# Edge phase: the index-load semaphore step and the gather queue's wait values rescaled to share one loop counter

A Trainium2 kernel in raw Bass, reviewed for correctness before it was run.

## The reference

~~~python
import numpy as np
import jax
import jax.numpy as jnp
def _softmax(x, axis=-1):
    return jax.nn.softmax(x, axis=axis)
def _gelu(x):
    return jax.nn.gelu(x, approximate=True)
def _silu(x):
    return jax.nn.silu(x)
def _sigmoid(x):
    return jax.nn.sigmoid(x)
def _layernorm(x, axis=-1, eps=1e-05):
    m = jnp.mean(x, axis=axis, keepdims=True)
    v = jnp.var(x, axis=axis, keepdims=True)
    return (x - m) / jnp.sqrt(v + eps)
def _scatter_add(tgt, idx, src, axis=0):
    return tgt.at[idx].add(src)
def _segment_sum(src, seg, n):
    return jax.ops.segment_sum(src, seg, n)
kernel_name = 'mk_gnn_resnorm_d2_gnn_r8_d7928c'
def setup_inputs(seed: int=0):
    np.random.seed(seed)
    _w = jnp.asarray
    def _rec_inputs():
        import jax
        import jax.numpy as jnp
        _gk = jax.random.key(seed)
        x = -0.0004287 + 1 * jax.random.normal(jax.random.fold_in(_gk, 1), (6250, 160), jnp.float32)
        src = jax.random.randint(jax.random.fold_in(_gk, 2), (200000,), 0, 6250, jnp.int32)
        dst = jnp.minimum((6250 * jax.random.uniform(jax.random.fold_in(_gk, 3), (200000,)) ** 2.0).astype(jnp.int32), 49999)
        _o = jnp.argsort(dst, stable=True)
        src = src[_o]
        dst = dst[_o]
        edge_attr_10 = jax.random.uniform(jax.random.fold_in(_gk, 12), (200000, 10), jnp.float32, 0.0, 1)
        edge_attr_4 = 0.000486536 + 0.999406 * jax.random.normal(jax.random.fold_in(_gk, 13), (200000, 4), jnp.float32)
        edge_attr_64 = 0.000127647 + 1.00004 * jax.random.normal(jax.random.fold_in(_gk, 14), (200000, 64), jnp.float32)
        node_vec1 = -0.00786984 + 0.999612 * jax.random.normal(jax.random.fold_in(_gk, 15), (6250, 1), jnp.float32)
        node_vec1_n2 = -0.00786984 + 0.999612 * jax.random.normal(jax.random.fold_in(_gk, 16), (6250, 1), jnp.float32)
        node_vec1_n3 = -0.00786984 + 0.999612 * jax.random.normal(jax.random.fold_in(_gk, 17), (6250, 1), jnp.float32)
        return (x, src, dst, edge_attr_10, edge_attr_4, edge_attr_64, node_vec1, node_vec1_n2, node_vec1_n3)
    x, src, dst, edge_attr_10, edge_attr_4, edge_attr_64, node_vec1, node_vec1_n2, node_vec1_n3 = _rec_inputs()
    def _L0_gnn_setup():
        import jax, jax.numpy as jnp
        import numpy as np
        N = 3125
        E = 50000
        S = 64
        V = 32
        NB = 10
        H = 100
        WN = 192
        MID = 96
        NUM_NEIGHBORS = 16.0
        C_S = float(np.sin(np.pi / 8.0))
        C_X = float(np.cos(np.pi / 8.0))
        SQRT3 = float(np.sqrt(3.0))
        def fctp_scalar_attr(xs, xv, attr, Ws, Wv):
            s = xs * attr @ Ws
            v = jnp.einsum('nuc,uo->noc', xv * attr[:, :, None], Wv)
            return (s, v)
        key = jax.random.key(seed)
        k = jax.random.split(key, 24)
        def w(i, shape):
            return jax.random.normal(k[i], shape, jnp.float32) / np.sqrt(float(shape[0]))
        return {'node_input': jax.random.normal(k[0], (N, S + 3 * V), jnp.float32), 'node_attr': jax.random.normal(k[1], (N, 1), jnp.float32), 'node_crystal_attr': jax.random.normal(k[2], (N, 1), jnp.float32), 'sym_mask': jax.random.normal(k[3], (N, 1), jnp.float32), 'edge_attr': jax.random.normal(k[4], (E, 4), jnp.float32), 'edge_length_embedded': jax.random.uniform(k[5], (E, NB), dtype=jnp.float32), 'edge_src': jax.random.randint(k[6], (E,), 0, N), 'edge_dst': jax.random.randint(k[7], (E,), 0, N), 'Ws_sc_a': w(8, (S, S)), 'Wv_sc_a': w(9, (V, V)), 'Ws_sc_c': w(10, (S, S)), 'Wv_sc_c': w(11, (V, V)), 'Ws_l1_a': w(12, (S, S)), 'Wv_l1_a': w(13, (V, V)), 'Ws_l1_c': w(14, (S, S)), 'Wv_l1_c': w(15, (V, V)), 'W_fc1': w(16, (NB, H)), 'W_fc2': w(17, (H, WN)), 'Ws_l2_a': w(18, (MID, MID)), 'Wv_l2_a': w(19, (MID, MID)), 'Ws_l2_c': w(20, (MID, MID)), 'Wv_l2_c': w(21, (MID, MID)), 'Ws_l3': w(22, (MID, S)), 'Wv_l3': w(23, (MID, V))}
    _L0_gnn_all = _L0_gnn_setup()
    _L0_gnn_in = {k: v for k, v in _L0_gnn_all.items() if k in ('Ws_sc_a', 'Wv_sc_a', 'Ws_sc_c', 'Wv_sc_c', 'Ws_l1_a', 'Wv_l1_a', 'Ws_l1_c', 'Wv_l1_c', 'W_fc1', 'W_fc2', 'Ws_l2_a', 'Wv_l2_a', 'Ws_l2_c', 'Wv_l2_c', 'Ws_l3', 'Wv_l3')}
    del _L0_gnn_all
    def _L1_gnn_setup():
        import jax, jax.numpy as jnp
        import numpy as np
        N, E = (5000, 80000)
        S_IN, V_IN = (64, 32)
        S_MID, V_MID = (96, 128)
        S_OUT, V_OUT = (96, 32)
        R = 64
        FC_HID = 64
        W_NUMEL = 64 + 64 + 32 + 32 + 32
        NUM_NEIGHBORS = 16.0
        def _inv(d):
            return 1.0 / jnp.sqrt(jnp.float32(d))
        def _forward(node_features, node_attr, edge_attr, edge_scalars, lin1_ws, lin1_wv, fc_w1, fc_w2, sc_ws, sc_wv, lin2_ws, lin2_wv, edge_src, edge_dst):
            n = node_features.shape[0]
            s = node_features[:, :S_IN]
            v = node_features[:, S_IN:].reshape(n, V_IN, 3)
            a = node_attr
            sc_s = s @ sc_ws * a * _inv(S_IN)
            sc_v = jnp.einsum('nci,cd->ndi', v, sc_wv) * a[:, :, None] * _inv(V_IN)
            h_s = s @ lin1_ws * a * _inv(S_IN)
            h_v = jnp.einsum('nci,cd->ndi', v, lin1_wv) * a[:, :, None] * _inv(V_IN)
            hid = jax.nn.silu(edge_scalars @ fc_w1 * _inv(R))
            w = hid @ fc_w2 * _inv(FC_HID)
            w1, w2, w3, w4, w5 = jnp.split(w, [64, 128, 160, 192], axis=-1)
            es = h_s[edge_src]
            ev = h_v[edge_src]
            e0 = edge_attr[:, :1]
            e1 = edge_attr[:, 1:4]
            m_s1 = w1 * es * e0
            m_s2 = w4 * jnp.einsum('eci,ei->ec', ev, e1) * _inv(3)
            m_v1 = (w2 * es)[:, :, None] * e1[:, None, :]
            m_v2 = w3[:, :, None] * ev * e0[:, :, None]
            m_v3 = w5[:, :, None] * jnp.cross(ev, e1[:, None, :]) * _inv(2)
            mid_s = jnp.concatenate([m_s1, m_s2], axis=-1)
            mid_v = jnp.concatenate([m_v1, m_v2, m_v3], axis=1)
            inv_nn = 1.0 / jnp.sqrt(jnp.float32(NUM_NEIGHBORS))
            agg_s = jax.ops.segment_sum(mid_s, edge_dst, num_segments=n) * inv_nn
            agg_v = jax.ops.segment_sum(mid_v, edge_dst, num_segments=n) * inv_nn
            o_s = agg_s @ lin2_ws * a * _inv(S_MID)
            o_v = jnp.einsum('nci,cd->ndi', agg_v, lin2_wv) * a[:, :, None] * _inv(V_MID)
            pre_s = sc_s + o_s
            pre_v = sc_v + o_v
            scalars = jax.nn.silu(pre_s[:, :64])
            gates = jax.nn.sigmoid(pre_s[:, 64:96])
            gated = gates[:, :, None] * pre_v
            return jnp.concatenate([scalars, gated.reshape(n, 3 * V_OUT)], axis=-1)
        key = jax.random.key(seed)
        ks = jax.random.split(key, 13)
        return {'node_features': jax.random.normal(ks[0], (N, S_IN + 3 * V_IN), jnp.float32), 'node_attr': jnp.ones((N, 1), jnp.float32), 'edge_src': jax.random.randint(ks[1], (E,), 0, N), 'edge_dst': jax.random.randint(ks[2], (E,), 0, N), 'edge_attr': jax.random.normal(ks[3], (E, 4), jnp.float32), 'edge_scalars': jax.random.normal(ks[4], (E, R), jnp.float32), 'lin1_ws': jax.random.normal(ks[5], (S_IN, S_IN), jnp.float32), 'lin1_wv': jax.random.normal(ks[6], (V_IN, V_IN), jnp.float32), 'fc_w1': jax.random.normal(ks[7], (R, FC_HID), jnp.float32), 'fc_w2': jax.random.normal(ks[8], (FC_HID, W_NUMEL), jnp.float32), 'sc_ws': jax.random.normal(ks[9], (S_IN, S_OUT), jnp.float32), 'sc_wv': jax.random.normal(ks[10], (V_IN, V_OUT), jnp.float32), 'lin2_ws': jax.random.normal(ks[11], (S_MID, S_OUT), jnp.float32), 'lin2_wv': jax.random.normal(ks[12], (V_MID, V_OUT), jnp.float32)}
    _L1_gnn_all = _L1_gnn_setup()
    _L1_gnn_in = {k: v for k, v in _L1_gnn_all.items() if k in ('lin1_ws', 'lin1_wv', 'fc_w1', 'fc_w2', 'sc_ws', 'sc_wv', 'lin2_ws', 'lin2_wv')}
    del _L1_gnn_all
    return {'x': x, 'src': src, 'dst': dst, 'edge_attr_10': edge_attr_10, 'edge_attr_4': edge_attr_4, 'edge_attr_64': edge_attr_64, 'node_vec1': node_vec1, 'node_vec1_n2': node_vec1_n2, 'node_vec1_n3': node_vec1_n3, 'L0_gnn_Ws_sc_a': _L0_gnn_in['Ws_sc_a'], 'L0_gnn_Wv_sc_a': _L0_gnn_in['Wv_sc_a'], 'L0_gnn_Ws_sc_c': _L0_gnn_in['Ws_sc_c'], 'L0_gnn_Wv_sc_c': _L0_gnn_in['Wv_sc_c'], 'L0_gnn_Ws_l1_a': _L0_gnn_in['Ws_l1_a'], 'L0_gnn_Wv_l1_a': _L0_gnn_in['Wv_l1_a'], 'L0_gnn_Ws_l1_c': _L0_gnn_in['Ws_l1_c'], 'L0_gnn_Wv_l1_c': _L0_gnn_in['Wv_l1_c'], 'L0_gnn_W_fc1': _L0_gnn_in['W_fc1'], 'L0_gnn_W_fc2': _L0_gnn_in['W_fc2'], 'L0_gnn_Ws_l2_a': _L0_gnn_in['Ws_l2_a'], 'L0_gnn_Wv_l2_a': _L0_gnn_in['Wv_l2_a'], 'L0_gnn_Ws_l2_c': _L0_gnn_in['Ws_l2_c'], 'L0_gnn_Wv_l2_c': _L0_gnn_in['Wv_l2_c'], 'L0_gnn_Ws_l3': _L0_gnn_in['Ws_l3'], 'L0_gnn_Wv_l3': _L0_gnn_in['Wv_l3'], 'L1_gnn_lin1_ws': _L1_gnn_in['lin1_ws'], 'L1_gnn_lin1_wv': _L1_gnn_in['lin1_wv'], 'L1_gnn_fc_w1': _L1_gnn_in['fc_w1'], 'L1_gnn_fc_w2': _L1_gnn_in['fc_w2'], 'L1_gnn_sc_ws': _L1_gnn_in['sc_ws'], 'L1_gnn_sc_wv': _L1_gnn_in['sc_wv'], 'L1_gnn_lin2_ws': _L1_gnn_in['lin2_ws'], 'L1_gnn_lin2_wv': _L1_gnn_in['lin2_wv']}
def reference(x, src, dst, edge_attr_10, edge_attr_4, edge_attr_64, node_vec1, node_vec1_n2, node_vec1_n3, L0_gnn_Ws_sc_a, L0_gnn_Wv_sc_a, L0_gnn_Ws_sc_c, L0_gnn_Wv_sc_c, L0_gnn_Ws_l1_a, L0_gnn_Wv_l1_a, L0_gnn_Ws_l1_c, L0_gnn_Wv_l1_c, L0_gnn_W_fc1, L0_gnn_W_fc2, L0_gnn_Ws_l2_a, L0_gnn_Wv_l2_a, L0_gnn_Ws_l2_c, L0_gnn_Wv_l2_c, L0_gnn_Ws_l3, L0_gnn_Wv_l3, L1_gnn_lin1_ws, L1_gnn_lin1_wv, L1_gnn_fc_w1, L1_gnn_fc_w2, L1_gnn_sc_ws, L1_gnn_sc_wv, L1_gnn_lin2_ws, L1_gnn_lin2_wv):
    import jax
    import jax.numpy as jnp
    def _L0_gnn_ref(node_input, node_attr, node_crystal_attr, sym_mask, edge_attr, edge_length_embedded, edge_src, edge_dst, Ws_sc_a, Wv_sc_a, Ws_sc_c, Wv_sc_c, Ws_l1_a, Wv_l1_a, Ws_l1_c, Wv_l1_c, W_fc1, W_fc2, Ws_l2_a, Wv_l2_a, Ws_l2_c, Wv_l2_c, Ws_l3, Wv_l3):
        import jax, jax.numpy as jnp
        import numpy as np
        N = 3125
        E = 50000
        S = 64
        V = 32
        NB = 10
        H = 100
        WN = 192
        MID = 96
        NUM_NEIGHBORS = 16.0
        C_S = float(np.sin(np.pi / 8.0))
        C_X = float(np.cos(np.pi / 8.0))
        SQRT3 = float(np.sqrt(3.0))
        def fctp_scalar_attr(xs, xv, attr, Ws, Wv):
            s = xs * attr @ Ws
            v = jnp.einsum('nuc,uo->noc', xv * attr[:, :, None], Wv)
            return (s, v)
        n = node_input.shape[0]
        xs = node_input[:, :S]
        xv = node_input[:, S:].reshape(n, V, 3)
        ssa, sva = fctp_scalar_attr(xs, xv, node_attr, Ws_sc_a, Wv_sc_a)
        ssc, svc = fctp_scalar_attr(xs, xv, node_crystal_attr, Ws_sc_c, Wv_sc_c)
        s_s, s_v = (ssa + ssc, sva + svc)
        l1a_s, l1a_v = fctp_scalar_attr(xs, xv, node_attr, Ws_l1_a, Wv_l1_a)
        l1c_s, l1c_v = fctp_scalar_attr(xs, xv, node_crystal_attr, Ws_l1_c, Wv_l1_c)
        x1s, x1v = (l1a_s + l1c_s, l1a_v + l1c_v)
        weight = jax.nn.silu(edge_length_embedded @ W_fc1) @ W_fc2
        w0 = weight[:, :S]
        w1 = weight[:, S:2 * S]
        w2 = weight[:, 2 * S:2 * S + V]
        w3 = weight[:, 2 * S + V:]
        gs = x1s[edge_src]
        gv = x1v[edge_src]
        e_s = edge_attr[:, :1]
        e_v = edge_attr[:, 1:]
        mid0a = w0 * gs * e_s
        mid0b = w3 * (jnp.einsum('euc,ec->eu', gv, e_v) / SQRT3)
        mid1a = w1[:, :, None] * gs[:, :, None] * e_v[:, None, :]
        mid1b = w2[:, :, None] * gv * e_s[:, :, None]
        edge_feat = jnp.concatenate([mid0a, mid0b, mid1a.reshape(-1, 3 * S), mid1b.reshape(-1, 3 * V)], axis=-1)
        agg = jax.ops.segment_sum(edge_feat, edge_dst, num_segments=n) / np.sqrt(NUM_NEIGHBORS)
        m_s = agg[:, :MID]
        m_v = agg[:, MID:].reshape(n, MID, 3)
        l2a_s, l2a_v = fctp_scalar_attr(m_s, m_v, node_attr, Ws_l2_a, Wv_l2_a)
        l2c_s, l2c_v = fctp_scalar_attr(m_s, m_v, node_crystal_attr, Ws_l2_c, Wv_l2_c)
        m_s, m_v = (l2a_s + l2c_s, l2a_v + l2c_v)
        o_s, o_v = fctp_scalar_attr(m_s, m_v, sym_mask, Ws_l3, Wv_l3)
        out_s = C_S * s_s + C_X * o_s
        out_v = C_S * s_v + C_X * o_v
        return jnp.concatenate([out_s, out_v.reshape(n, 3 * V)], axis=-1)
    def _L1_gnn_ref(node_features, node_attr, edge_src, edge_dst, edge_attr, edge_scalars, lin1_ws, lin1_wv, fc_w1, fc_w2, sc_ws, sc_wv, lin2_ws, lin2_wv):
        import jax, jax.numpy as jnp
        import numpy as np
        N, E = (5000, 80000)
        S_IN, V_IN = (64, 32)
        S_MID, V_MID = (96, 128)
        S_OUT, V_OUT = (96, 32)
        R = 64
        FC_HID = 64
        W_NUMEL = 64 + 64 + 32 + 32 + 32
        NUM_NEIGHBORS = 16.0
        def _inv(d):
            return 1.0 / jnp.sqrt(jnp.float32(d))
        def _forward(node_features, node_attr, edge_attr, edge_scalars, lin1_ws, lin1_wv, fc_w1, fc_w2, sc_ws, sc_wv, lin2_ws, lin2_wv, edge_src, edge_dst):
            n = node_features.shape[0]
            s = node_features[:, :S_IN]
            v = node_features[:, S_IN:].reshape(n, V_IN, 3)
            a = node_attr
            sc_s = s @ sc_ws * a * _inv(S_IN)
            sc_v = jnp.einsum('nci,cd->ndi', v, sc_wv) * a[:, :, None] * _inv(V_IN)
            h_s = s @ lin1_ws * a * _inv(S_IN)
            h_v = jnp.einsum('nci,cd->ndi', v, lin1_wv) * a[:, :, None] * _inv(V_IN)
            hid = jax.nn.silu(edge_scalars @ fc_w1 * _inv(R))
            w = hid @ fc_w2 * _inv(FC_HID)
            w1, w2, w3, w4, w5 = jnp.split(w, [64, 128, 160, 192], axis=-1)
            es = h_s[edge_src]
            ev = h_v[edge_src]
            e0 = edge_attr[:, :1]
            e1 = edge_attr[:, 1:4]
            m_s1 = w1 * es * e0
            m_s2 = w4 * jnp.einsum('eci,ei->ec', ev, e1) * _inv(3)
            m_v1 = (w2 * es)[:, :, None] * e1[:, None, :]
            m_v2 = w3[:, :, None] * ev * e0[:, :, None]
            m_v3 = w5[:, :, None] * jnp.cross(ev, e1[:, None, :]) * _inv(2)
            mid_s = jnp.concatenate([m_s1, m_s2], axis=-1)
            mid_v = jnp.concatenate([m_v1, m_v2, m_v3], axis=1)
            inv_nn = 1.0 / jnp.sqrt(jnp.float32(NUM_NEIGHBORS))
            agg_s = jax.ops.segment_sum(mid_s, edge_dst, num_segments=n) * inv_nn
            agg_v = jax.ops.segment_sum(mid_v, edge_dst, num_segments=n) * inv_nn
            o_s = agg_s @ lin2_ws * a * _inv(S_MID)
            o_v = jnp.einsum('nci,cd->ndi', agg_v, lin2_wv) * a[:, :, None] * _inv(V_MID)
            pre_s = sc_s + o_s
            pre_v = sc_v + o_v
            scalars = jax.nn.silu(pre_s[:, :64])
            gates = jax.nn.sigmoid(pre_s[:, 64:96])
            gated = gates[:, :, None] * pre_v
            return jnp.concatenate([scalars, gated.reshape(n, 3 * V_OUT)], axis=-1)
        return _forward(node_features, node_attr, edge_attr, edge_scalars, lin1_ws, lin1_wv, fc_w1, fc_w2, sc_ws, sc_wv, lin2_ws, lin2_wv, edge_src, edge_dst)
    x = _layernorm(x + _L0_gnn_ref(x, node_vec1, node_vec1_n2, node_vec1_n3, edge_attr_4, edge_attr_10, src, dst, L0_gnn_Ws_sc_a, L0_gnn_Wv_sc_a, L0_gnn_Ws_sc_c, L0_gnn_Wv_sc_c, L0_gnn_Ws_l1_a, L0_gnn_Wv_l1_a, L0_gnn_Ws_l1_c, L0_gnn_Wv_l1_c, L0_gnn_W_fc1, L0_gnn_W_fc2, L0_gnn_Ws_l2_a, L0_gnn_Wv_l2_a, L0_gnn_Ws_l2_c, L0_gnn_Wv_l2_c, L0_gnn_Ws_l3, L0_gnn_Wv_l3), axis=-1)
    x = _layernorm(x + _L1_gnn_ref(x, node_vec1, src, dst, edge_attr_4, edge_attr_64, L1_gnn_lin1_ws, L1_gnn_lin1_wv, L1_gnn_fc_w1, L1_gnn_fc_w2, L1_gnn_sc_ws, L1_gnn_sc_wv, L1_gnn_lin2_ws, L1_gnn_lin2_wv), axis=-1)
    return x
_drawn_inputs = setup_inputs
def setup_inputs(seed=0):
    import zlib
    import numpy as np
    out = dict(_drawn_inputs(seed))
    spreads = {}
    factors = {}
    for name, (base, spread) in spreads.items():
        noise = np.random.default_rng([zlib.crc32(name.encode()), seed]).standard_normal(out[name].shape)
        drawn = base * np.exp(spread * noise) if base else spread * noise
        out[name] = jnp.asarray(drawn.astype(out[name].dtype))
    for name, factor in factors.items():
        out[name] = (out[name] * factor).astype(out[name].dtype)
    return out
~~~

## The kernel before

This version passed the check below.

Parts that the change does not touch are left out, as marked.

~~~python
from contextlib import ExitStack
import numpy as np
import concourse.bass as bass
from concourse import mybir
F32 = mybir.dt.float32
I32 = mybir.dt.int32
ALU = mybir.AluOpType
ACT = mybir.ActivationFunctionType
P = 128
NODES, EDGES = 6250, 200000
S, V = 64, 32
V3 = 3 * V
D = V3 + S
NB0, H0 = 10, 100
NB1, H1 = 64, 64
MID = 96
S1 = 96
TPU, UPB = 5, 2
NBODY = 5
NT = TPU * UPB * NBODY
NPAD = NT * P
assert NPAD > NODES and (TPU * UPB) % 2 == 0
TPG = 4
GE = TPG * P
GPB = 4
BODIES = -(-EDGES // (GE * GPB))
G = BODIES * GPB
EPAD = G * GE
T = G * TPG
WIN = 40
assert WIN == 40 and all(((n >> 3) * 205) >> 10 == n // WIN for n in range(NPAD))
SUMW = NPAD + WIN
GQ = 4
GP = G // GQ
assert GP * GQ == G and GP <= P
TAB = 4
EXTRA_BITS = 8
assert NPAD // WIN - 1 < 1 << EXTRA_BITS
WPITCH = 256
WARM_UP = 5
HALF = NT // 2
GAP, ROW = 82, 164
MEAN, VAR = 80, 81
AHEAD = 2
STEP = 2 * TPG
INDEX_BUFFERS = 4
assert BODIES % 2 == 0 and NT % 2 == 0 and INDEX_BUFFERS == 4
GATHERED = 16 * TPG
C_S, C_X = float(np.sin(np.pi / 8)), float(np.cos(np.pi / 8))
INV_NN = 0.25
EPS = 1e-5
R3, R2 = 1 / float(np.sqrt(3)), 1 / float(np.sqrt(2))
class Layer:
    def __init__(self, index):
        self.index = index
        self.wn = 192 if index == 0 else 256
        self.used = 320 if index == 0 else 512
        self.act_scales = 3 if index == 0 else 4
        self.tiles_per_product = 1 if index == 0 else 2
        self.kin = NB0 if index == 0 else 2 * NB1
        self.hid = H0 if index == 0 else 2 * H1
        self.group_cols = GE // self.tiles_per_product
        self.silu_scale = 1.0 if index == 0 else 1 / float(np.sqrt(NB1))
def kept_tensors(nc, ctx):
    w = {}
# ... lines 66 to 71 left out
    ):
        w[name] = ctx.enter_context(nc.sbuf_tensor("k_" + name, shape, dt))
    w["index"] = [ctx.enter_context(nc.sbuf_tensor(f"k_index{k}", [P, STEP], I32)) for k in range(INDEX_BUFFERS)]
# ... lines 75 to 82 left out
def setup_phase(nc, d, w, sums):
    with ExitStack() as ctx:
        def sb(name, shape, dt=F32):
            return ctx.enter_context(nc.sbuf_tensor(name, shape, dt))
        def sem(name):
            return ctx.enter_context(nc.semaphore(name))
        CHUNKS = (0, 2, 6, 14, 22, 30, 40, NT)
        STORES = (0, 10, 20, 30, 40, 46, NT)
        PIECES, BY_ACT = 8, 1
        RING = 40
        BANKS, IDENTITIES = 5, 10
# ... lines 94 to 107 left out
        ps_out = ctx.enter_context(nc.psum_tensor("ps_out", [P, 512], F32))
        ps_before = ctx.enter_context(nc.psum_tensor("ps_before", [P, 512], F32))
        ps_centre = ctx.enter_context(nc.psum_tensor("ps_centre", [P, 512], F32))
        ps_node = [ctx.enter_context(nc.psum_tensor(f"s_psn{b}", [P, 512], F32)) for b in range(BANKS)]
        node_in, attr_in, weights_in, l_in = (sem(n) for n in ("node_in", "attr_in", "weights_in", "l_in"))
        x_in = [sem(f"s_x_in{c}") for c in range(len(CHUNKS) - 1)]
        dst_in, dtile_in, index_in = sem("dst_in"), sem("dtile_in"), sem("s_index_in")
        padded = sem("padded")
        identity, iota_made, earlier_made, zero_made, minus_made = (
# ... lines 117 to 125 left out
        SCALES = (
# ... lines 127 to 132 left out
        CENTRED_SCALES = (("node_s1", 0, 160, 1 / 8), ("node_v1", 0, V3, 1 / float(np.sqrt(V))),
                          ("node_v1", V3, 2 * V3, 0.5 / float(np.sqrt(V))))
        OTHERS = ("fc1_0", "fc2_0", "fc1_1", "fc2_1", "node_s1", "node_v1", "out1")
# ... lines 136 to 138 left out
        def _(sp):
# ... lines 140 to 142 left out
            def store(c):
                a, b = STORES[c], STORES[c + 1]
                sp.wait_ge(h_ready, b)
                at = a % RING
                for odd in range(2):
                    first, last = tile_of(a + odd), tile_of(b - 2 + odd) + 1
                    sp.dma_start(d["table0"][first * P:last * P, :].rearrange("(k p) n -> p k n", p=P),
                                 h0[:, at + odd:at + b - a:2, :]).then_inc(h_out if c else first_out, 16)
            load(0)
            sp.dma_start(w["node_v0"][:, :], d["node_v0"]).then_inc(node_in, 16)
# ... lines 153 to 160 left out
            for k in range(INDEX_BUFFERS):
                sp.dma_start(w["index"][k][:, :], d["src"][:, STEP * k:STEP * (k + 1)]).then_inc(index_in, 16)
            for c in range(len(STORES) - 1):
                store(c)
# ... lines 165 to 177 left out
            sp.wait_ge(tab_in, 16)
            sp.wait_ge(index_in, 16 * INDEX_BUFFERS)
        @block.gpsimd
        def _(pool):
            nc.gpsimd.memset(w["ident"][:, :], 0.0).then_inc(made, 1)
            nc.gpsimd.memset(zero[:, :], 0.0).then_inc(zero_made, 1)
            nc.gpsimd.memset(minus[:, :, :], 0.0).then_inc(made, 1)
            nc.gpsimd.memset(earlier[:, :], 1.0).then_inc(made, 1)
            pool.wait_ge(made, 3)
            nc.gpsimd.affine_select(out=w["ident"][:, :], in_=w["ident"][:, :], compare_op=ALU.not_equal, fill=1.0,
                                    base=0, pattern=[[-1, P]], channel_multiplier=1).then_inc(identity, 1)
# ... lines 189 to 237 left out
        def _(pe):
# ... lines 239 to 242 left out
            def project(k):
                if k in CHUNKS:
                    pe.wait_ge(padded, CHUNKS.index(k) + 1)
                    pe.wait_ge(x_in[CHUNKS.index(k)], 32)
                at_least(pe, h_ready, k - BANKS + 1)
                out = ps_node[k % BANKS][:, 0:2 * D].rearrange("p (a n) -> p a n", a=2)
# ... lines 249 to 318 left out
                dve.wait_ge(grp, 8 + q)
                nc.vector.tensor_tensor(part_sum[:, q + 1:q + 2], part_sum[:, q:q + 1], extra_f[:, q:q + 1], ALU.add).then_inc(grp, 1)
            def table_entries():
                dve.wait_ge(grp, 11)
                dve.wait_ge(counted, 1)
                nc.vector.tensor_tensor(entries[:, :, 2], part_sum[:, :], ps_before[0:GP, 0:1].broadcast_to([GP, GQ]),
                                        ALU.add).then_inc(grp, 1)
            def add_centre():
                dve.wait_ge(centre_mm, 1)
                nc.vector.tensor_tensor(w["node_v1"][:, :], w["node_v1"][:, :], ps_centre[:, 0:192], ALU.add).then_inc(centred, 1)
                nc.vector.tensor_tensor(w["node_s1"][:, :], w["node_s1"][:, :], ps_centre[:, 192:352], ALU.add).then_inc(centred, 1)
            def relative():
                dve.wait_ge(lo_in, 16)
                dve.wait_ge(dtile_in, 16)
                nc.vector.scalar_tensor_tensor(
                    out=w["dst_rel"][:, 0:T].rearrange("p (g t) -> p g t", t=TPG),
                    in0=dst_tile[:, :].rearrange("p (g t) -> p g t", t=TPG), scalar=float(NPAD - 1),
                    in1=lo_all[:, :].unsqueeze(2).broadcast_to([P, G, TPG]), op0=ALU.min, op1=ALU.subtract).then_inc(rel_made, 1)
            for c in range(len(CHUNKS) - 1):
                nc.vector.memset(x_v[V3:P, CHUNKS[c] * P:CHUNKS[c + 1] * P], 0.0).then_inc(padded, 1)
            dve.wait_ge(attr_in, 16)
            for k in range(NT):
                add_c(k)
                if k == 8:
                    small()
                if k == 13:
                    lowest()
                if k == 17:
                    highest()
                if k == 25:
                    lowest_kept()
                if k == 27:
                    spans()
                if k == 29:
                    extras()
                if k == 31:
                    totals()
                if k in (33, 34, 35):
                    partial(k - 33)
                if k == 38:
                    table_entries()
                if k == 45:
                    add_centre()
            for c in range(2):
                nc.vector.tensor_tensor(w["masked"][:, :, c], w["attr"][:, :, c], w["attr"][:, :, 2], ALU.mult)
            dve.wait_ge(iota_made, 1)
            nc.vector.tensor_copy(w["iota"][:, :], iota_i[:, :]).then_inc(rel_made, 1)
            relative()
            dve.wait_ge(rel_made, 2)
def edge_phase(nc, d, w, sums, nodes, layer):
    L = layer.index
    table_dram = d[f"table{L}"]
    BASE_LOADS = 32 if L == 0 else 16
    with ExitStack() as ctx:
        def sb(name, shape, dt=F32):
            return ctx.enter_context(nc.sbuf_tensor(f"e{L}_{name}", shape, dt))
        def psum(name, shape):
            return ctx.enter_context(nc.psum_tensor(f"e{L}_{name}", shape, F32))
        def sem(name):
            return ctx.enter_context(nc.semaphore(f"e{L}_{name}"))
        index, dst_rel = w["index"], w["dst_rel"]
        attr = [sb(f"attr{q}", [P, 2 * TPG, 6]) for q in range(2)]
        inputs = [sb(f"inputs{q}", [P, 2 * layer.group_cols]) for q in range(2)]
        rows = [sb(f"rows{j}", [P, TPG, D]) for j in range(GPB)]
        msg = [sb(f"msg{b}", [P, TPG, layer.used]) for b in range(2)]
        hidden = [sb(f"hidden{b}", [layer.hid, layer.group_cols]) for b in range(2)]
        match = [sb(f"match{j}", [P, TPG, 5, WIN]) for j in range(GPB)]
        match_x, msg_x = sb("match_x", [P, 5, WIN]), sb("msg_x", [P, layer.used])
        e_kept = [sb(f"e_kept{q}", [P, 2 * TPG, 6]) for q in range(2)]
        ps_w = [psum(f"w{b}", [P, TPG * WPITCH]) for b in range(2)]
        ps_h = psum("h", [P, GE])
        sum_banks = [psum(f"sum{b}", [P, 512]) for b in range(2)]
        ps_sum = [bank[:, 0:4 * WIN].rearrange("p (c n) -> p c n", n=WIN) for bank in sum_banks]
        ps_base = sum_banks[1][:, 4 * WIN:512]
        xb = sb("xb", [P, 2 * P])
        self_t = sb("self_t", [P, V3 + S1]) if L else None
        ps_misc = psum("misc", [P, 512])
        iota = ps_misc[:, 0:WIN]
        e_p = ps_misc[:, 64:112].rearrange("p (t c) -> p t c", c=6)
        prepared, zeroed = sem("prepared"), sem("zeroed")
        index_in = [sem(f"index_in{k}") for k in range(INDEX_BUFFERS)]
        attr_in = [sem(f"attr_in{q}") for q in range(2)]
        inputs_in = [sem(f"inputs_in{q}") for q in range(2)]
        gathered = [sem(f"gathered{j}") for j in range(GPB)]
        msg_done = [sem(f"msg_done{j}") for j in range(GPB)]
        hid_done, silu_done, w_done = sem("hid_done"), sem("silu_done"), sem("w_done")
        e_copied, scaled = sem("e_copied"), sem("scaled")
        matched = sem("matched")
        sum_done, added = sem("sum_done"), sem("added")
        x_rel, x_tile, x_matched, x_sum_done, x_added = (sem(n) for n in ("x_rel", "x_tile", "x_matched", "x_sum_done", "x_added"))
        base_in, base_part, self_ready, self_out = (
            sem(n) for n in ("base_in", "base_part", "self_ready", "self_out"))
        block = ctx.enter_context(nc.Block())
        @block.sync
        def _(sp):
            def load(i, q, k):
                later = not (isinstance(i, int) and i == 0)
                if later:
                    for j in (2 * q, 2 * q + 1):
                        sp.wait_ge(gathered[j], GATHERED * i)
                    sp.dma_start(index[k][:, :], d["src"][:, bass.ds((2 * i + q + 2) * STEP, STEP)]).then_inc(index_in[k], 16)
                    sp.wait_ge(hid_done, GPB * i - GPB + 2 * q + 2)
                cols = 2 * layer.group_cols
                if L == 0 and not later:
                    sp.wait_ge(zeroed, 2)
                sp.dma_start(inputs[q][0:layer.kin, :], d[f"inputs{L}"][:, bass.ds((2 * i + q) * cols, cols)]).then_inc(inputs_in[q], 16)
                if later:
                    sp.wait_ge(sum_done, GPB * i - GPB + 2 * q + 2)
                sp.dma_start(attr[q][:, :, :], d["edge_attr"][:, bass.ds((2 * i + q) * STEP, STEP), :]).then_inc(attr_in[q], 16)
            def load_base(i):
                if not (isinstance(i, int) and i == 0):
                    sp.wait_ge(sum_done, GPB * i - GPB + 2)
                rows_of = bass.ds(i * P, P)
                if L == 0:
                    sp.dma_start(nodes[:, bass.ds(i, 1), :], d["x"][rows_of, :].rearrange("(k p) n -> p k n", p=P)).then_inc(base_in, 16)
                    sp.dma_start(xb[:, :], d["xT"][rows_of, :]).then_inc(base_in, 16)
                else:
                    sp.dma_start(xb[:, :], d["yT"][rows_of, :]).then_inc(base_in, 16)
            def store_self(i):
                sp.wait_ge(self_ready, i + 1)
                sp.dma_start(d["self1"][bass.ds(i * P, P), :], self_t[:, :]).then_inc(self_out, 16)
            def body(i, parity, with_base):
                for q in range(2):
                    load(i, q, (2 * parity + q + 2) % INDEX_BUFFERS)
                if with_base:
                    load_base(i)
                if with_base and L == 1 and not (isinstance(i, int) and i == 0):
                    store_self(i - 1)
            for parity in range(2):
                body(parity, parity, True)
            with sp.Fori(1, NT // 2) as pair:
                for parity in range(2):
                    body(2 * pair + parity, parity, True)
            if L == 1:
                store_self(NT - 1)
            with sp.Fori(NT // 2, BODIES // 2) as pair:
                for parity in range(2):
                    body(2 * pair + parity, parity, False)
            if L == 1:
                sp.wait_ge(self_out, 16 * NT)
        @block.gpsimd
        def _(pool):
            def gather(count, parity, j):
                k = 2 * parity + j // 2
                if not isinstance(count, int):
                    used = pool.snap(2 * count + 16 * parity)
                    pool.wait_ge(prepared, 1)
                    pool.wait_ge(index_in[k], count)
                    pool.wait_ge(msg_done[j], used)
                elif parity:
                    pool.wait_ge(msg_done[j], 16)
                for t in range(TPG):
                    c = (j % 2) * TPG + t
                    pool.indirect_dma_start(
                        out=rows[j][:, t, :], out_offset=None, in_=table_dram,
                        in_offset=bass.IndirectOffsetOnAxis(ap=index[k][:, c:c + 1], axis=0),
                    ).then_inc(gathered[j], 16)
            for parity in range(2):
                for j in range(GPB):
                    gather(0, parity, j)
            with pool.Fori(16, 8 * BODIES, 16) as count:
                for parity in range(2):
                    for j in range(GPB):
                        gather(count, parity, j)
        @block.scalar
        def _(act):
            def scale_matches(i, j):
                g, q, e0 = GPB * i + j, j // 2, (j % 2) * TPG
                act.wait_ge(hid_done, g + 1)
                at_least(act, w_done, g - 1)
                nc.scalar.activation(hidden[j % 2][:, :], ps_h[0:layer.hid, 0:layer.group_cols], ACT.Silu,
                                     scale=layer.silu_scale).then_inc(silu_done, 1)
                if j % 2 == 0:
                    act.wait_ge(attr_in[q], 16 * i + 16)
                act.wait_ge(matched, g + 1)
                for t in range(TPG):
                    for c, e in enumerate((1, 2, 3, 0)[:layer.act_scales]):
                        last = nc.scalar.activation(match[j][:, t, c, :], match[j][:, t, 4, :], ACT.Copy,
                                                    scale=attr[q][:, e0 + t, e:e + 1])
                last.then_inc(scaled, 1)
            for j in range(GPB):
                scale_matches(0, j)
            with act.Fori(1, BODIES) as i:
                for j in range(GPB):
                    scale_matches(i, j)
        @block.tensor
        def _(pe):
            def hid(i, j):
                if j % 2 == 0:
                    pe.wait_ge(inputs_in[j // 2], 16 * i + 16)
                at_least(pe, silu_done, GPB * i + j)
                n = layer.group_cols
                nc.tensor.matmul(ps_h[0:layer.hid, 0:n], w[f"fc1_{L}"][:, :], inputs[j // 2][:, (j % 2) * n:(j % 2) * n + n],
                                 start=True, stop=True).then_inc(hid_done, 1)
            def edge_weights(i, o):
                j = o % GPB
                pe.wait_ge(silu_done, GPB * i + o + 1)
                used, body = (o - 2) % GPB, i + (o - 2) // GPB
                if not (isinstance(body, int) and body < 0):
                    pe.wait_ge(msg_done[used], 16 * body + 16)
                fc2, n = w[f"fc2_{L}"], layer.wn
                for u in range(TPG // layer.tiles_per_product):
                    for h in range(layer.tiles_per_product):
                        c0, k = (u + 2 * h) * WPITCH, fc2.shape[0] // layer.tiles_per_product
                        last = nc.tensor.matmul(ps_w[j % 2][:, c0:c0 + n], hidden[j % 2][k * h:k * h + k, u * P:(u + 1) * P],
                                                fc2[k * h:k * h + k, :], start=True, stop=True)
                last.then_inc(w_done, 1)
            def tile_sums(out, m, m5, opens, closes):
                def product(g, c0, f, which, n=1, first=False, end=False):
                    return nc.tensor.matmul(out[32 * g:32 * g + 32, c0:c0 + n, :], m[:, f:f + 32],
                                            m5[:, which:which + n, :], start=first and opens, stop=end and closes)
                product(0, 0, 64, 0, n=3, first=True)
                product(1, 0, 96, 0, n=3, first=True)
                product(2, 0, 128, 3, first=True)
                product(3, 3, 224, 0, first=True)
                if L == 0:
                    product(2, 1, 160, 3)
                    product(3, 3, 256, 1)
                    product(0, 3, 0, 3, end=True)
                    product(1, 3, 32, 3, end=True)
                    product(2, 2, 192, 3, end=True)
                    return product(3, 3, 288, 2, end=True)
                product(2, 1, 160, 3)
                product(3, 0, 352, 2)
                product(0, 3, 0, 3, end=True)
                product(1, 3, 32, 3, end=True)
                product(2, 2, 320, 1)
                product(3, 0, 480, 1)
                product(2, 2, 448, 0)
                product(3, 1, 384, 0)
                product(2, 3, 256, 1)
                product(3, 1, 416, 2)
                product(2, 3, 288, 2, end=True)
                return product(3, 2, 192, 3, end=True)
            def base(i):
                pe.wait_ge(base_in, BASE_LOADS * i + BASE_LOADS)
                if L == 0:
                    both = ps_base[:, 0:2 * D].rearrange("p (a n) -> p a n", a=2)
                    nc.tensor.matmul(both[:, :, 0:V3], xb[:, 0:P], w["node_v0"][:, 192:384], start=True, stop=True)
                    return nc.tensor.matmul(both[:, :, V3:D], xb[:, P:2 * P], w["node_s0"][:, 256:384], start=True, stop=True)
                nc.tensor.matmul(ps_base[:, 0:V3], xb[:, 0:P], w["node_v1"][:, V3:2 * V3], start=True, stop=True)
                return nc.tensor.matmul(ps_base[:, V3:V3 + S1], xb[:, P:2 * P], w["node_s1"][:, S:S + S1], start=True, stop=True)
            def sum_group(i, o, with_base=False):
                g, j = GPB * i + o, o % GPB
                extras = pe.value_load(w["table"][0:1, bass.ds(g, 1), 1:2], min_val=0, max_val=NPAD // WIN - 1)
                pe.wait_ge(msg_done[j], 16 * (i + o // GPB) + 16)
                pe.wait_ge(scaled, g + 1)
                for t in range(TPG):
                    last = tile_sums(ps_sum[j % 2], msg[j % 2][:, t, :], match[j][:, t, :, :], t == 0, t == TPG - 1)
                if with_base:
                    last = base(i)
                last.then_inc(sum_done, 1)
                with pe.If(extras):
                    before = pe.value_load(w["table"][0:1, bass.ds(g, 1), 2:3], min_val=0, max_val=G * (NPAD // WIN))
                    with pe.Fori(0, extras) as x:
                        with pe.Fori(0, TPG) as t:
                            pe.wait_ge(x_matched, TPG * (before + x) + t + 1)
                            tile_sums(ps_sum[j % 2], msg_x, match_x, True, True).then_inc(x_sum_done, 1)
            if L == 0:
                pe.wait_ge(zeroed, 4)
            for j in range(GPB):
                hid(0, j)
                if j >= 1:
                    edge_weights(0, j - 1)
# ... lines 583 to 585 left out
            for c in range(WARM_UP):
                nc.tensor.matmul(ps_h[:, 0:256], w["ident"][:, :], w["fc2_1"][:, :], start=True, stop=True)
            with pe.Fori(1, NT) as i:
                for j in range(GPB):
                    hid(i, j)
                    edge_weights(i, j - 1)
                    sum_group(i, j - 2, j == 3)
            with pe.Fori(NT, BODIES) as i:
                for j in range(GPB):
                    hid(i, j)
                    edge_weights(i, j - 1)
                    sum_group(i, j - 2)
            edge_weights(BODIES, -1)
            sum_group(BODIES, -2)
            sum_group(BODIES, -1)
        @block.vector
        def _(dve):
# ... lines 603 to 611 left out
            def rel_of(g):
                return dst_rel[:, bass.ds(g * TPG, TPG)]
            def match_group(g, into):
                return nc.vector.tensor_tensor(into[:, :, 4, :], iota_t, rel_of(g).unsqueeze(2).broadcast_to([P, TPG, WIN]),
                                               ALU.is_equal)
            def window_of(g):
                both = dve.value_load(w["table"][0:1, bass.ds(g, 1), 0:1], min_val=0, max_val=(NPAD << EXTRA_BITS) - 1)
                return (nc.s_assert_within(both >> EXTRA_BITS, 0, NPAD - 1,
                                           skip_runtime_bounds_check_because="setup keeps destinations below NPAD"),
                        nc.s_assert_within(both & ((1 << EXTRA_BITS) - 1), 0, NPAD // WIN - 1,
                                           skip_runtime_bounds_check_because="a span is below NPAD"))
            def node_terms(i):
                row = nodes[:, bass.ds(i, 1), :].rearrange("p k n -> p (k n)")
                if L == 0:
                    nc.vector.scalar_tensor_tensor(out=features(row), in0=halves(ps_base[:, 0:D]), scalar=w["attr"][:, bass.ds(i, 1), 0],
                                                   in1=features(row), op0=ALU.mult, op1=ALU.add).then_inc(base_part, 1)
                    dve.wait_ge(base_part, i + 1)
                    nc.vector.scalar_tensor_tensor(out=features(row), in0=halves(ps_base[:, D:2 * D]), scalar=w["attr"][:, bass.ds(i, 1), 1],
                                                   in1=features(row), op0=ALU.mult, op1=ALU.add)
                    return
                at_least(dve, self_out, 16 * i)
                nc.vector.tensor_scalar(self_t[:, :], ps_base[:, 0:V3 + S1], w["ars"][:, bass.ds(i, 1)], None, ALU.mult).then_inc(self_ready, 1)
                nc.vector.tensor_scalar(features(row), features(row), nodes[:, bass.ds(i, 1), MEAN], w["rs"][:, bass.ds(i, 1)],
                                        ALU.subtract, ALU.mult)
            def add_group(i, o, window_at, earlier, count, with_base=False):
                g, j = GPB * i + o, o % GPB
                start, extras = window_at
                window = ps_sum[j % 2]
                dve.wait_ge(sum_done, g + 1)
                dve.wait_ge(earlier, count)
                at = sums[:, :, bass.ds(start, WIN)]
                nc.vector.tensor_tensor(at, at, window, ALU.add).then_inc(added, 1)
                if with_base:
                    node_terms(i)
                with dve.If(extras):
                    before = dve.value_load(w["table"][0:1, bass.ds(g, 1), 2:3], min_val=0, max_val=G * (NPAD // WIN))
                    with dve.Fori(0, extras) as x:
                        dve.wait_ge(added, g + 1)
                        nc.vector.tensor_scalar(rel_of(g), rel_of(g), -float(WIN), None, ALU.add).then_inc(x_rel, 1)
                        there = nc.s_assert_within(
                            start + (x + 1) * WIN, 0, NPAD - 1,
                            skip_runtime_bounds_check_because="extras count the whole windows up to a destination below NPAD")
                        at = sums[:, :, bass.ds(there, WIN)]
                        e0 = (j % 2) * TPG
                        with dve.Fori(0, TPG) as t:
                            done = TPG * (before + x) + t + 1
                            dve.wait_ge(x_rel, 2 * before + x + 1)
                            nc.vector.tensor_tensor(match_x[:, 4:5, :], iota.unsqueeze(1),
                                                    dst_rel[:, bass.ds(g * TPG + t, 1)].unsqueeze(2).broadcast_to([P, 1, WIN]),
                                                    ALU.is_equal).then_inc(x_tile, 1)
                            nc.vector.tensor_copy(msg_x[:, 0:layer.used].unsqueeze(1), msg[j % 2][:, bass.ds(t, 1), 0:layer.used])
                            dve.wait_ge(x_tile, done)
                            for c, e in enumerate((1, 2, 3, 0)):
                                last = nc.vector.tensor_tensor(
                                    match_x[:, c:c + 1, :], match_x[:, 4:5, :],
                                    e_kept[j // 2][:, bass.ds(t + e0, 1), e:e + 1].broadcast_to([P, 1, WIN]), ALU.mult)
                            last.then_inc(x_matched, 1)
                            dve.wait_ge(x_sum_done, done)
                            nc.vector.tensor_tensor(at, at, window, ALU.add).then_inc(x_added, 1)
                            dve.wait_ge(x_added, done)
                    with dve.Fori(0, extras) as x:
                        dve.wait_ge(x_rel, 2 * before + extras + x)
                        nc.vector.tensor_scalar(rel_of(g), rel_of(g), float(WIN), None, ALU.add).then_inc(x_rel, 1)
            def messages(i, j):
# ... lines 676 to 701 left out
                nc.vector.tensor_tensor(comps(m[:, :, 128:224]), w_v(128), comps(r[:, :, 64:160]), ALU.mult)
                window_at = None if isinstance(g, int) and g == 0 else window_of(g - 1)
                last = nc.vector.tensor_tensor(comps(m[:, :, 224:320]), w_v(160), comps(r[:, :, 64:160]), ALU.mult)
                if L == 1:
# ... lines 706 to 711 left out
            for j in range(GPB):
                window_at = messages(0, j)
                if j >= 1:
                    add_group(0, j - 1, window_at, matched, j + 1 + AHEAD, j == 2)
            with dve.Fori(1, NT) as i:
                for j in range(GPB):
                    window_at = messages(i, j)
                    add_group(i, j - 1, window_at, matched, GPB * i + j + 1 + AHEAD, j == 2)
            with dve.Fori(NT, BODIES) as i:
                for j in range(GPB):
                    window_at = messages(i, j)
                    add_group(i, j - 1, window_at, matched, GPB * i + j + 1 + AHEAD)
            add_group(BODIES, -1, window_of(G - 1), added, G - 1)
            dve.wait_ge(added, G)
def layer0_nodes_phase(nc, d, w, sums, nodes):
    with ExitStack() as ctx:
        def sb(name, shape):
            return ctx.enter_context(nc.sbuf_tensor(f"m_{name}", shape, F32))
        def psum(name, shape):
            return ctx.enter_context(nc.psum_tensor(f"m_{name}", shape, F32))
        def sem(name):
            return ctx.enter_context(nc.semaphore(f"m_{name}"))
        TRANSPOSE, COPY, NEXT, SCALE = 5, 6, 10, 11
        RING_T, RING_H = 15, 10
        LAST = 45
# ... lines 737 to 742 left out
        ps_next = [psum(f"next{b}", [P, 512]) for b in range(3)]
        index_in = sem("index_in")
        yT_out = [sem(f"yT_out{u}") for u in range(RING_T // TPU)]
        h_out = [sem(f"h_out{u}") for u in range(RING_H // TPU)]
# ... lines 747 to 750 left out
        @block.gpsimd
        def _(pool):
            for n in range(NT):
                pool.wait_ge(agg_mm, n + 1)
                nc.gpsimd.memset(sums[:, :, n * P:(n + 1) * P if n < NT - 1 else SUMW], 0.0)
        @block.sync
        def _(sp):
            for k in range(INDEX_BUFFERS):
                sp.dma_start(w["index"][k][:, :], d["src"][:, STEP * k:STEP * (k + 1)]).then_inc(index_in, 16)
            def rows(name, a, b):
                return d[name][a * P:b * P, :].rearrange("(k p) n -> p k n", p=P)
# ... lines 762 to 776 left out
            for u in range(len(h_out)):
                sp.wait_ge(h_out[u], 16 * (len(range(u, NT // TPU, len(h_out))) + (u == LAST // TPU % len(h_out))))
            sp.wait_ge(index_in, 16 * INDEX_BUFFERS)
        @block.scalar
        def _(act):
# ... lines 782 to 879 left out
def layer1_nodes_phase(nc, d, w, sums, nodes):
    with ExitStack() as ctx:
        def sb(name, shape):
            return ctx.enter_context(nc.sbuf_tensor(f"f_{name}", shape, F32))
        def sem(name):
            return ctx.enter_context(nc.semaphore(f"f_{name}"))
        O1 = V3 + S1
        RING, BANKS = 6, 8
        BATCHES = (0, 10, 20, 30, 40, 46, NT)
        DEVIATIONS, RECIPROCALS, SHIFTS, NORMS = 5, 6, 7, 8
        CHUNKS = (0, 5, 15, 30, NT)
        STORES = (0, 5, 10, 15, 20, 25, 30, 35, 40, 45, 48, NT)
# ... lines 892 to 898 left out
        ps = [ctx.enter_context(nc.psum_tensor(f"f_ps{b}", [P, 512], F32)) for b in range(BANKS)]
# ... lines 900 to 926 left out
        def _(act):
# ... lines 928 to 942 left out
            for turn in range(NT + NORMS):
                if turn < NT:
                    gates(turn)
                if turn - DEVIATIONS in BATCHES[1:]:
                    deviations(BATCHES.index(turn - DEVIATIONS) - 1)
                for _ in range(2):
                    b = sum(end <= normalized for end in BATCHES[1:])
# ... lines 950 to 955 left out
        def _(dve):
            def before_gates(n):
                dve.wait_ge(agg_mm, n + 1)
                if n in CHUNKS:
                    dve.wait_ge(self_in[CHUNKS.index(n)], 16)
                at_least(dve, gated, n - RING + 1)
                nc.vector.scalar_tensor_tensor(out=pre[n % RING][:, :], in0=ps[n % BANKS][:, 0:O1], scalar=w["attr"][:, n, 0:1],
# ... lines 963 to 989 left out
            for turn in range(NT + SHIFTS + 1):
# ... lines 991 to 1000 left out
                if turn - RECIPROCALS in BATCHES[1:]:
                    reciprocals(BATCHES.index(turn - RECIPROCALS) - 1)
                if turn - SHIFTS in BATCHES[1:]:
                    shifts(BATCHES.index(turn - SHIFTS) - 1)
INPUTS = (
    ("x", (NPAD, ROW), F32), ("xT_v", (V3, NPAD), F32), ("xT_s", (P, NPAD // 2), F32), ("xT", (NPAD, 2 * P), F32),
    ("attr", (P, NT, 3), F32),
    ("src", (P, T + 2 * STEP), I32), ("dst_tile", (P, T), I32), ("dst_by_group", (GP, GQ, GE), I32),
    ("edge_attr", (P, T, 6), F32), ("inputs0", (NB0, EPAD), F32), ("inputs1", (2 * NB1, EPAD // 2), F32),
    ("fc1_0", (P, H0), F32), ("fc2_0", (H0, 192), F32), ("fc1_1", (P, P), F32), ("fc2_1", (P, 256), F32),
# ... lines 1011 to 1013 left out
SCRATCH = (
# ... lines 1015 to 1017 left out
def build(nc):
    d = {name: nc.dram_tensor("in_" + name, shape, dt, kind="ExternalInput").ap() for name, shape, dt in INPUTS}
    d["out"] = nc.dram_tensor("out", (NPAD, D), F32, kind="ExternalOutput").ap()
    for name, shape, dt in SCRATCH:
        d[name] = nc.dram_tensor("scratch_" + name, shape, dt).ap()
    with ExitStack() as ctx:
        w = kept_tensors(nc, ctx)
        sums = ctx.enter_context(nc.sbuf_tensor("sums", [P, 4, SUMW], F32))
        setup_phase(nc, d, w, sums)
        nodes = ctx.enter_context(nc.sbuf_tensor("nodes", [P, NT, ROW], F32))
# ... lines 1028 to 1031 left out
def lay_out(inputs):
# ... lines 1033 to 1058 left out
    r["attr"] = by_partition(padded(np.concatenate([a["node_vec1"], a["node_vec1_n2"], a["node_vec1_n3"]], 1), NPAD))
    r["src"] = by_partition(padded(a["src"], EPAD + 2 * STEP * P))
    dst = padded(a["dst"], EPAD, NODES)
    r["dst_tile"] = by_partition(dst)
# ... lines 1063 to 1100 left out
def kernel(**inputs):
    import concourse.bacc as bacc
    from concourse.bass_utils import run_bass_kernel_spmd
    nc = bacc.Bacc("TRN2", target_bir_lowering=False, num_devices=1)
# ... lines 1105 to 1109 left out
~~~

## The change

The gather loop on the Pool queue needs two thresholds per group: one for the index load and one for the release of the row buffer. Index loads now raise `index_in[k]` by 32 instead of 16, so the loop counter equals both the index threshold and the even-body `msg_done` threshold. The odd-body threshold is computed once per trip as `odd = count + 16`. This replaces a `pool.snap(...)` before every gather and cuts register work on the queue that issues the indirect DMAs.

~~~diff
--- before.py
+++ after.py
@@ -415,9 +415,9 @@
                 later = not (isinstance(i, int) and i == 0)
                 if later:
                     for j in (2 * q, 2 * q + 1):
                         sp.wait_ge(gathered[j], GATHERED * i)
-                    sp.dma_start(index[k][:, :], d["src"][:, bass.ds((2 * i + q + 2) * STEP, STEP)]).then_inc(index_in[k], 16)
+                    sp.dma_start(index[k][:, :], d["src"][:, bass.ds((2 * i + q + 2) * STEP, STEP)]).then_inc(index_in[k], 32)
                     sp.wait_ge(hid_done, GPB * i - GPB + 2 * q + 2)
                 cols = 2 * layer.group_cols
                 if L == 0 and not later:
                     sp.wait_ge(zeroed, 2)
@@ -457,12 +457,11 @@
             if L == 1:
                 sp.wait_ge(self_out, 16 * NT)
         @block.gpsimd
         def _(pool):
-            def gather(count, parity, j):
+            def gather(count, used, parity, j):
                 k = 2 * parity + j // 2
                 if not isinstance(count, int):
-                    used = pool.snap(2 * count + 16 * parity)
                     pool.wait_ge(prepared, 1)
                     pool.wait_ge(index_in[k], count)
                     pool.wait_ge(msg_done[j], used)
                 elif parity:
@@ -474,13 +473,15 @@
                         in_offset=bass.IndirectOffsetOnAxis(ap=index[k][:, c:c + 1], axis=0),
                     ).then_inc(gathered[j], 16)
             for parity in range(2):
                 for j in range(GPB):
-                    gather(0, parity, j)
-            with pool.Fori(16, 8 * BODIES, 16) as count:
+                    gather(0, 0, parity, j)
+            with pool.Fori(32, 16 * BODIES, 32) as count:
+                odd = count + 16
+                pool.compute_val(odd)
                 for parity in range(2):
                     for j in range(GPB):
-                        gather(count, parity, j)
+                        gather(count, odd if parity else count, parity, j)
         @block.scalar
         def _(act):
             def scale_matches(i, j):
                 g, q, e0 = GPB * i + j, j // 2, (j % 2) * TPG
~~~

## The check

The check is the build for the chip, then a run in the instruction-level simulator with its race detector on. The run must end, and the outputs must be finite and agree with the reference within bounds. The ways it can end:

A. it passes
B. a data race: two accesses to the same memory (SBUF, PSUM or DRAM) that nothing orders, a PSUM bank conflict among them
C. a semaphore race: a wait that different increments can meet, or an increment or clear that is not ordered with a wait and can change what the wait sees
D. deadlock or hang: instructions wait on each other for ever, whether the build finds the cycle, the simulator stops, or the run times out
E. NaN or inf turns up in an output or on the way
F. wrong values: finite, but they differ from the reference by more than the check allows
G. a read of memory that was never written or still holds another tile's data, or an access out of bounds
H. the build refuses the kernel: no space, an operand or instruction that the hardware rules do not allow, or a check of the builder such as low-precision accumulation
I. the chip stops the program with an error

## The review, before the run

**Trip count.** `BODIES` is ceil(200000 / 2048) = 98. The old loop `Fori(16, 784, 16)` runs count = 16..768, which is 48 trips. The new `Fori(32, 1568, 32)` runs 32..1536, also 48 trips. With the unrolled pair that makes 49 pairs, or 98 bodies. Safe.

**`index_in[k]`: written by SP loads, waited on by Pool.** Bodies 0 and 1 use the four index buffers that the previous phase loaded, so their gathers take the integer branch and never wait on this semaphore. `load(i, q, k)` with i ≥ 1 fetches step 2i+q+2, the indices of body i+1, into `k = (2 * parity + q + 2) % 4`.
- Body 1 fills k = 0, 1 for body 2, and body 2 fills k = 2, 3 for body 3.
- For pair p, each of the four semaphores has received exactly p loads, so its value is 32p.
- The loop counter is also 32p, so `pool.wait_ge(index_in[k], count)` matches on every trip.

Body 97 issues one extra load into k = 0, 1 from the padded tail of `src`. Nothing waits for it in this loop, exactly as before.

**Partial increments of a 32-step DMA.** The Trainium skill's "DMA: Bandwidth & Descriptors" allows a completion increment that is a larger multiple of 16, with the sequencer adding the excess. If that excess arrives early, the semaphore stands at 32(p-1)+16 plus some engine completions. It reaches 32p only when the last engine has landed its data.

The next load of the same buffer cannot lend its early increments. SP first waits `gathered[j] >= GATHERED * i` for both j of that q, with `GATHERED` = 64 and four gathers per group. Both Pool waits of the earlier trip have therefore passed before the semaphore moves again. No semaphore race and no overwrite of indices in use.

**`msg_done[j]`: release of `rows[j]`.** TensorE waits on `16 * body + 16`, so each body adds 16. A gather for body b may overwrite `rows[j]` once the value is 16b.
- Even body 2p needs 32p, which is `count`.
- Odd body 2p+1 needs 32p+16, which is `odd`.
- The old formula `2 * count + 16 * parity` with count = 16p gave the same two numbers.
- The unrolled odd body still waits for the constant 16.

The thresholds are neither too low (race on `rows`) nor too high (deadlock).

**Other users of the rescaled semaphore.** The only visible wait on the edge phase's `index_in` list is in `gather`. The setup and layer-0 node phases use separate single semaphores also called `index_in`, still at `16 * INDEX_BUFFERS` with 16 per load. They are different objects and are unaffected.

**Range.** `index_in` ends at 1568 for k = 0, 1 and 1536 for k = 2, 3. `gathered` already reaches 6272 in the version that passes, so the larger step brings no new size of value.

**Register value.** `odd` depends on the loop variable, and `pool.compute_val(odd)` stands inside the loop body, so it is evaluated again on every trip. If the call caches the value, the four odd gathers reuse it. If it only returns a value, the expression is lowered at each wait. Both give 32p+16. No code in the body rewrites `count`.

**Calls.** Both call sites pass the new four-argument order: `gather(0, 0, parity, j)` and `gather(count, odd if parity else count, parity, j)`.

**Data, layout, PSUM, numerics.** No access pattern, buffer, bank or arithmetic operation changes. Gather order and destinations are the same, so there is no new source of NaN, wrong values or uninitialised reads.

**Least trusted place.** The two builder-facing details deserve the least trust: `.then_inc(index_in[k], 32)` on an HWDGE load, in case the builder insists on exactly 16, and the behaviour of `compute_val` inside a dynamic loop. The DMA page supports the first, and the second is a plain sum of the loop counter and a constant.

Chances: A 82%, B 3%, C 3%, D 3%, E 0.5%, F 1.5%, G 1%, H 5%, I 1%.

Forecast: A.

## The result

The version failed with a semaphore race.

~~~text
SemaphoreRace: The program ends on core 0 but no engine of the core is ordered after these semaphore increments. Wait for each on core 0 before the program ends (a plain Pool drain also waits for Pool's own DMAs):
  semaphore $142 e0_index_in0: SP (I-884) (incremented it to 1568)
  semaphore $143 e0_index_in1: SP (I-911) (incremented it to 1568)
  semaphore $196 e1_index_in0: SP (I-6663) (incremented it to 1568)
  semaphore $197 e1_index_in1: SP (I-6690) (incremented it to 1568)
~~~

## The repair

A later version passed the same check. Against the failing version:

~~~diff
--- before.py
+++ after.py
@@ -448,18 +448,20 @@
                 body(parity, parity, True)
             with sp.Fori(1, NT // 2) as pair:
                 for parity in range(2):
                     body(2 * pair + parity, parity, True)
             if L == 1:
                 store_self(NT - 1)
             with sp.Fori(NT // 2, BODIES // 2) as pair:
                 for parity in range(2):
                     body(2 * pair + parity, parity, False)
+            for k in range(2):
+                sp.wait_ge(index_in[k], 16 * BODIES)
             if L == 1:
                 sp.wait_ge(self_out, 16 * NT)
         @block.gpsimd
         def _(pool):
             def gather(count, used, parity, j):
                 k = 2 * parity + j // 2
                 if not isinstance(count, int):
                     pool.wait_ge(prepared, 1)
                     pool.wait_ge(index_in[k], count)
~~~

## Why

**The count.** `load` skips the index DMA only for body 0. For odd bodies `(2 * parity + q + 2) % INDEX_BUFFERS` gives k = 0 and 1, so those buffers are loaded in bodies 1, 3, ..., 97. That is 49 loads of 32, or 1568, the value in the tool message. For even bodies k is 2 and 3, loaded in bodies 2, 4, ..., 96: 48 loads, or 1536.

The wait shown for this list is `pool.wait_ge(index_in[k], count)`, and `Fori(32, 16 * BODIES, 32)` ends at 1536. So k = 2 and 3 are waited on to their final value. For k = 0 and 1 the last step, 1536 to 1568, has no waiter. It belongs to the look-ahead load of body 97, which fetches indices for a body 98 that does not exist. `edge_phase` runs for both layers, hence the four entries.

**Why the change brought it out.** The same gap stood in the passing version: 49 × 16 = 784 against a last wait of 768. The only change to these increments is `.then_inc(index_in[k], 32)`.

The Trainium skill's "DMA: Bandwidth & Descriptors" offers an explanation. A DMA's 16 engine increments are strongly ordered writes, each landing after that engine's earlier writes. After the last index load SP issues the `attr[q]` load on the same queue. By that page's rule both 128-partition transfers use all 16 engines. ACT waits for the `attr[q]` load with `act.wait_ge(attr_in[q], 16 * i + 16)`. A waiter on the later DMA is thus ordered after the earlier DMA's 16 increments.

With a step of 32, the page says, the sequencer adds the excess. That excess is not an engine's ordered write, so the `attr` wait does not cover it. No other visible wait does. The message names SP as the incrementer, which fits but is weak evidence, since SP also issued the load.

This link is an inference. No run shows which half of the 32 the checker found unordered, or that it credits the `attr` wait. A wait in the lines left out that became too low after the rescale is not ruled out either.

**The repair.** It adds, after SP's last loop:

`for k in range(2):`
`sp.wait_ge(index_in[k], 16 * BODIES)`

`16 * BODIES` is 1568, the exact total for k = 0 and 1. SP cannot leave the phase before both increments have landed. This cures the fault: the missing order now exists. It cannot block for want of loads, since both loads were issued earlier on the same engine. Buffers k = 2 and 3 need nothing, because Pool already waits for 1536.

The repair leaves the step of 32, `odd`, `compute_val` and the new `gather` signature as they were. That version passed, so the rescaled thresholds were not at fault. Going back to steps of 16 together with the old loop bounds and waits would return to the version that passed; changing the step alone would leave Pool's waits too high. Not issuing the two useless loads in body 97 would also remove the unwaited increments (not run).

## On a chip

Harm is possible but not shown. No gather uses the last load's indices. The layer-0 node phase reloads the same `w["index"]` buffers, but by the DMA page's rule the data of the last load has landed once the `attr` wait is met, so if that phase starts after that wait outputs need not change. Still, an increment that lands after the program's last ordered point could leave a semaphore at an unexpected value for its next user. This rests on reading the code; no chip run is shown, and the checker is all that objected.

## The review in hindsight

The review found the very load and passed over it: "Body 97 issues one extra load into k = 0, 1 from the padded tail of `src`. Nothing waits for it in this loop, exactly as before." It took "as before" to mean safe, without asking what had ordered that increment before and whether the same thing still held.

It also wrote down both decisive numbers, "`index_in` ends at 1568 for k = 0, 1 and 1536 for k = 2, 3", but used them only to judge the range of values. Set beside the last loop count of 1536, they show an increment that no wait meets.

It even noted that the sequencer adds the excess of a 32 step, and then followed that excess only between trips, where Pool's next wait covers it. The end of the phase was not checked. The visible code shows that ends matter here: `sp.wait_ge(self_out, 16 * NT)`, `dve.wait_ge(added, G)` and setup's `sp.wait_ge(index_in, 16 * INDEX_BUFFERS)` are all closing waits, and `index_in[0]` and `index_in[1]` in the edge phase have none in the code shown.

Its trip counts and its thresholds for `count` and `odd` were right.

## What to carry to other kernels

For every semaphore, compare the final total of its increments with the highest value any engine waits for; a look-ahead load in the last trip often leaves one step unmet. When a change touches a semaphore's step, do this again even if the same gap passed before, because whatever ordered the old increment may not order the new one. A DMA step above 16 is posted in two parts by different agents, so an order that covers the engines' 16 need not cover the excess. A closing wait at the exact total cured it here.
